# A change to a kernel

A Trainium2 kernel in raw Bass. Each change is traced through the code before it is run; then its result is given, and at the end why.

## The inputs

From the reference program:

~~~python
kernel_name = 'mk_flamingo_gated_d2_seqx_r4_c89df9'
~~~

The reference program's inputs, by name, type and shape:

~~~text
x: float32 [8, 112, 512]
ctx_512: float32 [8, 375, 128]
g_xattn: float32 [2]
g_ffn: float32 [2]
L0_xattn_Wq: float32 [2048, 512]
L0_xattn_w_kc_q: float32 [16, 128, 384]
L0_xattn_w_kc_kv: float32 [16, 128, 128]
L0_xattn_W_qr: float32 [16, 384, 64]
L0_xattn_W_kr: float32 [16, 128, 64]
L0_xattn_Wo: float32 [512, 2048]
L0_ffn_w1: float32 [2048, 512]
L0_ffn_b1: float32 [2048]
L0_ffn_w2: float32 [512, 2048]
L0_ffn_b2: float32 [512]
L1_xattn_Wq: float32 [2048, 512]
L1_xattn_w_kc_q: float32 [16, 128, 384]
L1_xattn_w_kc_kv: float32 [16, 128, 128]
L1_xattn_W_qr: float32 [16, 384, 64]
L1_xattn_W_kr: float32 [16, 128, 64]
L1_xattn_Wo: float32 [512, 2048]
L1_ffn_W0: float32 [2048, 512]
L1_ffn_bias0: float32 [2048]
L1_ffn_W1: float32 [512, 2048]
L1_ffn_bias1: float32 [512]
~~~

## The kernel

This version passes the check below. Parts that the changes do not touch are left out, as marked.

~~~python
from contextlib import ExitStack
import concourse.bass as bass
from concourse import mybir
ALU = mybir.AluOpType
ACT = mybir.ActivationFunctionType
AX_X = mybir.AxisListType.X
F32 = mybir.dt.float32
F16 = mybir.dt.float16
BF16 = mybir.dt.bfloat16
ds = bass.ds
P = 128
B, S, D = 8, 112, 512
L, DC = 375, 128
H, K, DCQ, R = 16, 128, 384, 64
F = 2048
T = B * S
NT = T // P
HALF = T // 2
LC, LP = 3, L // 3
LPAD = L + 1
DK = D // P
QK = DCQ // P
FK = F // P
PAIRS = H // 2
ABS_W = 512
N_ABS = 2 * D * F // (P * ABS_W)
WC = 4
W_SCALE = 64.0
M_SCALE = 1024.0
P_SCALE = 2.0 ** 14
KV_SCALE = 64.0
MAGIC = 1.5 * 2.0 ** 23
EPS = 1e-5
TURN, SCORES, EXPS, NORM = ("T",), ("X",), ("E",), ("N",)
# ... lines 35 to 48 stand in the diff
    [TURN, SCORES, ("S", 2), ("K", 4), ("W", 0)],
    [TURN, SCORES, ("S", 3), ("K", 5), ("M", 0)],
    [TURN, SCORES, ("S", 4), ("K", 6), ("F", 0)],
    [TURN, SCORES, ("S", 5), ("K", 7), ("R", 0), ("Q", 0)],
    [TURN, SCORES, ("S", 6), ("K", 0), ("U", 1)],
# ... lines 54 to 67 stand in the diff
    [TURN, ("S", 2), EXPS, ("K", 4)],
    [TURN, ("S", 3), EXPS, ("K", 5), ("M", 0)],
    [TURN, ("S", 4), EXPS, ("K", 6)],
    [TURN, ("S", 5), EXPS, ("K", 7), ("R", 0), ("Q", 0)],
    [TURN, ("S", 6), EXPS, ("K", 0), ("U", 1)],
# ... lines 73 to 86 stand in the diff
    [SCORES, TURN, ("S", 2), NORM, ("W", 0)],
    [SCORES, TURN, ("S", 3), NORM, ("M", 0)],
    [SCORES, TURN, ("S", 4), NORM],
    [SCORES, TURN, ("S", 5), NORM, ("R", 0), ("Q", 0)],
    [SCORES, TURN, ("S", 6), NORM, ("U", 1)],
    [SCORES, TURN, ("S", 7), NORM],
])
GPSIMD = ([
    [NORM, ("K", 2)],
    [*ropes(2, 2, 1), NORM, ("K", 3)],
    [*ropes(3, 2, 1), NORM, ("K", 4)],
    [NORM, ("K", 5)],
    [NORM, ("K", 6)],
    [*ropes(0, 2, 1), NORM, ("K", 7)],
    [*ropes(1, 2, 1), NORM, ("K", 0)],
    [NORM, ("K", 1)],
], [
    [NORM, ("K", 2)], [NORM, ("K", 3)], [NORM, ("K", 4)], [NORM, ("K", 5)],
    [NORM, ("K", 6)], [NORM, ("K", 7)], [NORM, ("K", 0)], [NORM, ("K", 1)],
])
MARKS = ("X", "T", "E", "N", "H", "L", "V")
SPLIT_KINDS = ("A", "C", "U", "M", "Q", "R")
def flamingo(nc, x_d, out_d, w, tab):
    with ExitStack() as ctx:
# ... lines 111 to 114 left out
        kvT = sb("kvT", [P, 2, B * L], F16)
# ... lines 116 to 134 left out
        def view(region, at, shape, dt):
# ... lines 136 to 139 left out
            v = region[:, at:at + words]
# ... lines 141 to 146 left out
            return v, at + words
        ctx_hi, a = view(arena, 0, [H, T], F16)
        ctx_lo, a = view(arena, a, [H, T], F16)
        u_hi, a = view(arena, a, [H, D], F16)
        u_lo, a = view(arena, a, [H, D], F16)
# ... lines 152 to 162 left out
        wqr, a = view(scratch, a, [QK, 2 * R], F32)
        wkr_hi, a = view(scratch, a, [2 * R], F16)
        wkr_lo, a = view(scratch, a, [2 * R], F16)
        w_sb, a = view(scratch, a, [2 * R], F32)
# ... lines 167 to 176 left out
        prob, a = view(scratch, a, [2, 2, L], F32)
# ... lines 178 to 210 left out
        def load_pair(sp, layer, q, free=None, names=()):
            order = ("qr", "kcq", "wq") if layer == 1 or free is not None else ("wq", "kcq", "qr")
            for n in names or order + ("kckv", "wo"):
                src = w[f"{n}{layer}"][ds(q, 1)]
                if free is not None:
                    free(n)
                if n == "qr":
                    for h in range(2):
                        sp.dma_start(raw_qr[h * R:(h + 1) * R, :],
                                     src[:, :, h, :].rearrange("a p n -> (a p) n"))\
                            .then_inc(raw_sems[layer][n], 16)
                    continue
                dst = {"wq": raw_wq, "kcq": raw_kcq if layer == 0 else raw_kcq[:, 0:2 * DCQ],
# ... lines 224 to 228 left out
                sp.dma_start(dst, src).then_inc(raw_sems[layer][n], 16)
# ... lines 230 to 254 left out
        def norm_apply(dve, m, t, x):
# ... lines 256 to 258 left out
            nc.vector.tensor_scalar(xn_sb[:, t % 2, :], x[:, t, :], n_mv[:, t, 0:1],
                                    n_rstd[:, t:t + 1], ALU.subtract,
# ... lines 261 to 274 left out
        def norm_low(dve, m, t, bank):
            dve.wait_ge(m.high, t + 1)
            nc.vector.tensor_tensor(xnT[:, 1, :, t * P:(t + 1) * P],
                                    ps[:, bank, :].rearrange("p (c n) -> p c n", c=DK),
                                    xnT[:, 0, :, t * P:(t + 1) * P],
                                    ALU.subtract).then_inc(m.low, 1)
# ... lines 281 to 295 left out
        def start_scalar(act):
# ... lines 297 to 302 left out
            act.dma_start(ropeq[0:R, 5, :], tab["ropeq"][R:P, 5, :]).then_inc(s_ropeq, 16)
            act.dma_start(ropeq[R:P, 5, :], tab["ropeq"][0:R, 5, :]).then_inc(s_ropeq, 16)
# ... lines 305 to 360 left out
        def kv_halves(act, b):
            act.wait_ge(kv_turned, b + 1)
            nc.scalar.activation(kvT[:, 0, b * L:(b + 1) * L], ps[:, 6 + b % 2, 0:L],
                                 ACT.Copy).then_inc(kv_high, 1)
        def kvn_high(act, b):
            act.wait_ge(kv_roped, b // 2 + 1)
            nc.scalar.activation(kvn_hi[0:LP, b:b + 2], kvn[0:LP, b:b + 2], ACT.Copy,
                                 scale=KV_SCALE).then_inc(kvn_halved, 1)
        def kvn_low(dve, b):
            dve.wait_ge(kvn_halved, b // 2 + 1)
            nc.vector.scalar_tensor_tensor(
                kvn_lo[0:LP, b:b + 2].rearrange("p b c d -> p (b c d)"),
                kvn[0:LP, b:b + 2].rearrange("p b c d -> p (b c d)"), KV_SCALE,
                kvn_hi[0:LP, b:b + 2].rearrange("p b c d -> p (b c d)"),
                ALU.mult, ALU.subtract).then_inc(kvn_split, 1)
        def kv_lows(dve, b):
            dve.wait_ge(kv_high, b + 1)
            nc.vector.tensor_tensor(kvT[:, 1, b * L:(b + 1) * L], ps[:, 6 + b % 2, 0:L],
                                    kvT[:, 0, b * L:(b + 1) * L],
                                    ALU.subtract).then_inc(kv_low, 1)
        asum = stat[:, 216:248]
        w_absed = sem("ternary_weights_abs")
        abs_loaded = [sem(f"ternary_part_loaded{i}") for i in range(2)]
        def attention(layer):
            groups = [g for slot in TENSOR[layer] for g in slot if g[0] not in MARKS]
            order = [g for g in groups if g[0] not in ("S", "K", "F")]
            groups = [g for g in groups if g[0] != "Q"]
            NG = len(order)
            at = {g: i for i, g in enumerate(order)}
# ... lines 390 to 396 stand in the diff
            split_at = {g: i for i, g in enumerate(split_order)}
            tag = f"l{layer}"
            raw = raw_sems[layer]
            split_hi = sem(f"{tag}_weights_high")
            split_lo = sem(f"{tag}_weights_low")
            group_done = sem(f"{tag}_group_done")
            group_high = sem(f"{tag}_group_high")
            group_out = sem(f"{tag}_group_out")
            rope_add = sem(f"{tag}_rope_sums") if layer == 0 else None
            swapped = sem(f"{tag}_rope_swapped") if layer == 0 else None
            last_add = sem(f"{tag}_rope_last_sums") if layer == 0 else None
            k_done = sem(f"{tag}_k_done")
            k_out = sem(f"{tag}_k_out")
            taken = sem(f"{tag}_taken")
            padded = sem(f"{tag}_padded")
            k_high = sem(f"{tag}_k_high")
            k_ready = sem(f"{tag}_k_ready")
            scores_done = sem(f"{tag}_scores_done")
            max_done = sem(f"{tag}_max_done")
            exp_done = sem(f"{tag}_exp_done")
            recip_done = sem(f"{tag}_recip_done")
            prob_done = sem(f"{tag}_prob_done")
            turn_done = sem(f"{tag}_transposed")
            turn_high = sem(f"{tag}_transposed_high")
            turn_out = sem(f"{tag}_transposed_out")
            sum_done = sem(f"{tag}_weighted_sum")
            sum_high = sem(f"{tag}_sum_high")
            sum_out = sem(f"{tag}_sum_out")
            def nth(q, per, k):
                return q * per + k + 1
            def nth_group(q, g):
                return nth(q, NG, at[g]) + (NG if g in this else 0)
            def nth_split(q, g):
                return nth(q, NS, split_at[g]) + (NS if g in this else 0)
            def batch(p, s, back):
                return (p, s - back) if s >= back else (p - 1, s - back + B)
            def is_batch(p):
# ... lines 434 to 439 stand in the diff
                    return is_batch(batch(p, g[1], 3)[0])
                return is_batch(pair_of(p, g))
            def pair_of(p, g):
                return p if g in this or (g[0] == "K" and g[1] >= 2) else p + 1
            def bank(p, g):
                return ps[:, bank_of[g], :]
            def sums_ps(s):
                return bank(0, ("S", s))[:, 0:2 * S].rearrange("p (h n) -> p h n", h=2)
            def wait_bank(eng, p, g):
                here = [x for x in groups if bank_of[x] == bank_of[g]]
                i = here.index(g) - 1
                while True:
                    it = p if i >= 0 else p - 1
                    if isinstance(it, int) and it < -1:
                        return
                    if runs(it, here[i]):
                        break
                    i -= 1
                last = here[i]
                if last[0] == "S":
                    pair, s = batch(it, last[1], 3)
                    eng.wait_ge(sum_out, nth(pair, B, s))
                elif last[0] == "K":
                    eng.wait_ge(k_out, nth(pair_of(it, last), B, last[1]))
                elif last[0] == "F":
                    eng.wait_ge(group_out, nth_group(pair_of(it, last), ("Q", last[1])))
                else:
                    eng.wait_ge(group_out, nth_group(pair_of(it, last), last))
# ... lines 468 to 470 left out
            c_scale = 1.0 if layer == 0 else 1.0 / M_SCALE
            def pieces(p, g):
                kind, n = g[0], g[1]
                src = bank(p, g)
                if kind == "A":
                    return src[:, 0:HALF], qhk_hi[:, n % 2, :], qhk_lo[:, n % 2, :], 1.0 / W_SCALE
                if kind in ("C", "Q"):
# ... lines 478 to 480 left out
                if kind == "R":
                    return src[:, 0:2 * R], wkr_hi, wkr_lo, W_SCALE
                return src, mq_hi, mq_lo, M_SCALE
            with nc.Block() as block:
                @block.sync
                def _(sp):
                    if layer == 0:
                        start_sync(sp)
                    def swap(p, u):
                        g = ("B", u, 2)
                        if not runs(p, g):
                            return
                        q = pair_of(p, g)
                        sp.wait_ge(group_out, nth_group(q, g))
                        sp.dma_start(turned[0:R, 2, :], unswapped[R:P]).then_inc(swapped, 16)
                        sp.dma_start(turned[R:P, 2, :], unswapped[0:R]).then_inc(swapped, 16)
                    def weights(q, *names):
                        def free(n):
                            if n == "qr":
                                sp.wait_ge(group_done, nth_group(q - 1, ("R", 0)))
                            elif n in ("kckv", "wo"):
                                sp.wait_ge(group_done, nth_group(q - 1, last_u))
                            elif layer == 0:
                                sp.wait_ge(split_lo, nth(q - 1, 2, 0 if n == "wq" else 1))
                            else:
                                sp.wait_ge(group_done,
                                           nth_group(q - 1, ("M" if n == "wq" else "W", 0)))
                        load_pair(sp, layer, q, free, names)
# ... lines 509 to 520 left out
                    if layer == 0:
# ... lines 522 to 530 left out
                def _(pe):
                    def scores(p, s):
                        pe.wait_ge(group_out, nth_group(p, ("C" if layer == 0 else "Q",
# ... lines 534 to 538 left out
                        for i, (a, b) in enumerate(((qr_hi, kr_hi), (qr_hi, kr_lo), (qr_lo, kr_hi))):
                            for hh in range(2):
                                rows = slice(hh * R, (hh + 1) * R)
                                last = nc.tensor.matmul(scores_ps[:, hh, 0:L], a[rows, s, :],
                                                        b[rows, s % 2, 0:L],
                                                        start=(i == 0), stop=(i == 2))
                        last.then_inc(scores_done, 1)
                    def keys(p, g):
                        q, b = pair_of(p, g), g[1]
                        wait_bank(pe, p, g)
                        pe.wait_ge(group_out, nth_group(q, ("R", 0)))
                        if layer == 0 and first(p):
                            pe.wait_ge(kv_low, b + 1)
                        for i, (v, j) in enumerate(((wkr_hi, 0), (wkr_hi, 1), (wkr_lo, 0))):
                            last = nc.tensor.matmul(bank(p, g)[:, 0:L], v,
                                                    kvT[:, j, b * L:(b + 1) * L],
# ... lines 555 to 565 left out
                    def weigh(it, slot):
                        p, s = batch(it, slot, 3)
                        pe.wait_ge(turn_out, nth(p, B, s) + 1)
                        if layer == 0 and isinstance(p, int) and p == 0:
# ... lines 570 to 575 left out
                                last = nc.tensor.matmul(bank(it, ("S", slot))[:, 0:2 * S],
                                                        kv[0:LP, s, c, :],
                                                        pr[0:LP, s % 2, cols],
                                                        start=(c == 0 and i == 0),
                                                        stop=(c == LC - 1 and i == 2))
# ... lines 581 to 591 left out
                    def group(p, g):
# ... lines 593 to 603 left out
                        if layer == 0 and first(p) and g == ("A", 0):
                            pe.wait_ge(n0.low, (HALF + P - 1) // P)
                        if kind == "A":
# ... lines 607 to 612 left out
                        if kind in ("F", "Q"):
                            pe.wait_ge(group_out, nth_group(q, ("M", 0)))
# ... lines 615 to 622 left out
                        if kind == "B":
                            pe.wait_ge(group_out, nth_group(q, ("A", n)))
# ... lines 625 to 631 left out
                        if kind == "C":
                            pe.wait_ge(rope_add, nth(q, 4, 2 * n + 1))
                            pe.wait_ge(last_add, nth(q, 4, 2 * n + 1))
                            pe.wait_ge(group_out, nth_group(q, ("G", 0)))
                            for c in range(QK):
                                for h in range(2):
                                    cols = slice(h * R, (h + 1) * R)
# ... lines 639 to 641 left out
                        if kind == "G":
# ... lines 643 to 646 left out
                        if kind == "R":
                            pe.wait_ge(raw["qr"], nth(q, 1, 0) * 32)
                            last = nc.tensor.transpose(out[:, 0:2 * R], raw_qr[:, DCQ:DCQ + DC],
                                                       eye)
                        if kind == "U":
                            pe.wait_ge(raw["kckv"], nth(q, 1, 0) * 16)
                            pe.wait_ge(raw["wo"], nth(q, 1, 0) * 16)
                            last = nc.tensor.matmul(out, raw_kckv[:, hh, :], raw_wo[:, hh, :],
                                                    start=True, stop=True)
                        if kind == "W":
                            pe.wait_ge(raw["kcq"], nth(q, 1, 0) * 16)
                            pe.wait_ge(group_out, nth_group(q, ("G", 0)))
                            for h in range(2):
                                cols = slice(h * R, (h + 1) * R)
                                for c in range(QK):
                                    at_k = (h * QK + c) * K
                                    last = nc.tensor.matmul(out[:, cols],
                                                            raw_kcq[:, at_k:at_k + K],
                                                            wqr[:, c, cols],
                                                            start=(c == 0), stop=(c == QK - 1))
                        if kind == "M":
                            pe.wait_ge(raw["wq"], nth(q, 1, 0) * 16)
                            pe.wait_ge(group_out, nth_group(q, ("W", 0)))
                            for c in range(DK):
                                for h in range(2):
                                    at_q = h * D + c * P
                                    last = nc.tensor.matmul(
# ... lines 674 to 680 stand in the diff
                                if g[0] == "X":
                                    if is_batch(p):
                                        scores(p, s)
                                elif g[0] == "T":
                                    if is_batch(batch(p, s, 2)[0]):
                                        turn(*batch(p, s, 2))
                                elif g[0] not in MARKS and runs(p, g):
                                    group(p, g)
                            if layer == 0 and first(p):
                                for b in kv_behind.get(s, ()):
# ... lines 691 to 697 stand in the diff
                    pe.wait_ge(group_out, NG)
                    if layer == 0:
                        pe.wait_ge(kv_low, B)
                    iteration(0)
                    with pe.Fori(1, PAIRS - 1) as p:
                        iteration(p)
                    iteration(PAIRS - 1)
                    iteration(PAIRS, range(3))
                @block.scalar
                def _(act):
                    def exps(p, s):
                        act.wait_ge(max_done, nth(p, B, s))
                        act.wait_ge(turn_done, nth(p, B, s))
                        for hh in range(2):
                            last = nc.scalar.activation(
                                prob[0:S, s % 2, hh, :], scores_ps[0:S, hh, 0:L], ACT.Exp,
                                bias=mxn[0:S, s % 2, hh:hh + 1],
                                accum_out=rsum[0:S, s % 2, hh:hh + 1])
                        last.then_inc(exp_done, 1)
                    def turned_out(p, s):
                        act.wait_ge(turn_done, nth(p, B, s) + 2)
                        act.wait_ge(sum_done, nth(p, B, s))
                        nc.scalar.activation(
                            probT_hi[0:LP, s % 2, :].rearrange("p (c n) -> p c n", c=LC),
                            turn_ps[0:LP, :, 0:2 * S], ACT.Copy).then_inc(turn_high, 1)
                    def sums_high(p, s, slot):
                        act.wait_ge(sum_done, nth(p, B, s) + 2)
                        nc.scalar.activation(ctx_hi[:, ds(2 * p, 2), s * S:(s + 1) * S],
                                             sums_ps(slot), ACT.Copy,
                                             scale=1.0 / (P_SCALE * KV_SCALE)).then_inc(sum_high, 1)
                    def keys_out(p, g):
                        q, b = pair_of(p, g), g[1]
                        act.wait_ge(k_done, nth(q, B, b))
                        if not (first(p) or (isinstance(q, int) and q == 0 and b < 2)):
                            act.wait_ge(k_ready, nth(q, B, b - 2))
                        nc.scalar.activation(kr[:, b % 2, 0:L], bank(p, g)[:, 0:L], ACT.Copy,
                                             scale=1.0 / W_SCALE).then_inc(k_out, 1)
                    def group_hi(p, g):
                        if g[0] == "S":
                            sums_high(*batch(p, g[1], 3), g[1])
                        if g[0] == "K":
                            keys_out(p, g)
                        if g[0] not in SPLIT_KINDS:
                            return
                        q = pair_of(p, g)
                        act.wait_ge(group_done, nth_group(q, g))
                        if g[0] == "U":
                            nc.scalar.activation(u_hi[:, ds(2 * q + g[1], 1), :],
                                                 bank(p, g)[:, None, :], ACT.Copy,
                                                 scale=W_SCALE).then_inc(group_high, 1)
# ... lines 748 to 754 stand in the diff
                        if not (isinstance(q, int) and q == 0):
                            act.wait_ge(group_done, nth_group(q - 1, (("A", 3), ("B", 3, 1))[n]))
                        if n == 0:
                            dst, src = wq_hi.rearrange("p c n -> p (c n)"), raw_wq
                        else:
                            dst = kcq_hi
                            src = raw_kcq.rearrange("p (h n) -> p h n", h=2)[:, :, 0:DCQ]
                        nc.scalar.activation(dst, src, ACT.Copy,
                                             scale=W_SCALE).then_inc(split_hi, 1)
                    def iteration(p, slots=range(B)):
                        for s in slots:
                            for g in SCALAR[layer][s]:
                                if g[0] == "T":
                                    if is_batch(batch(p, s, 2)[0]):
                                        turned_out(*batch(p, s, 2))
                                elif g[0] == "E":
                                    if is_batch(p):
                                        exps(p, s)
                                elif g[0] == "H":
                                    if is_batch(p + 1):
                                        weights_high(p + 1, g[1])
                                elif g[0] == "V":
                                    if is_batch(p):
                                        absolute(p, g[1])
                                elif g[0] not in MARKS and runs(p, g):
                                    group_hi(p, g)
                            if layer == 0 and first(p):
                                for b in kv_behind.get(s, ()):
                                    kv_halves(act, b)
                                    if b % 2:
                                        kvn_high(act, b - 1)
                    def load_abs(p, i):
                        act.dma_start(wabs[:, i % 2:i % 2 + 1, :],
                                      w["w12"][ds(p, 1), :, i * ABS_W:(i + 1) * ABS_W]
                                      .rearrange("a p n -> p a n")).then_inc(abs_loaded[i % 2], 16)
                    def absolute(p, i):
                        if not (isinstance(p, int) and p == PAIRS - 1 and i == 3):
                            if not (isinstance(p, int) and p == 0 and i == 0):
                                act.wait_ge(w_absed, 4 * p + i)
                            load_abs(*((p, i + 1) if i < 3 else (p + 1, 0)))
                        act.wait_ge(abs_loaded[i % 2], 32 * p + 16 * (i // 2) + 16)
                        nc.scalar.activation(wabs[:, i % 2, :], wabs[:, i % 2, :], ACT.Abs,
                                             accum_out=asum[:, ds(4 * p + i, 1)])\
                            .then_inc(w_absed, 1)
                    if layer == 0:
                        start_scalar(act)
                        load_abs(0, 0)
# ... lines 802 to 808 stand in the diff
                        iteration(p)
                    iteration(PAIRS - 1)
                    iteration(PAIRS, range(3))
                @block.vector
                def _(dve):
                    def maxima(p, s):
                        dve.wait_ge(scores_done, nth(p, B, s))
                        nc.vector.tensor_reduce(mxn[0:S, s % 2, :], scores_ps[0:S, :, 0:L],
                                                AX_X, ALU.max, negate=True).then_inc(max_done, 1)
                    def reciprocals(p, s):
                        dve.wait_ge(exp_done, nth(p, B, s) + 1)
                        nc.vector.reciprocal(rinv[0:S, s % 2, :],
                                             rsum[0:S, s % 2, :]).then_inc(recip_done, 1)
                    def sums_low(p, s, slot):
                        dve.wait_ge(sum_high, nth(p, B, s))
                        nc.vector.scalar_tensor_tensor(
                            ctx_lo[:, ds(2 * p, 2), s * S:(s + 1) * S], sums_ps(slot),
                            1.0 / (P_SCALE * KV_SCALE),
                            ctx_hi[:, ds(2 * p, 2), s * S:(s + 1) * S],
                            ALU.mult, ALU.subtract).then_inc(sum_out, 1)
                    def rope(p, q, g):
                        _, u, j = g
                        src = bank(p, g)[:, 0:HALF].rearrange("p (b n) -> p b n", b=B // 2)
                        for dst, t in (((roped[:, u % 2, 0], 0), (turned[:, 1], 4)),
                                       ((roped[:, u % 2, 1], 1), (turned[:, 0], 3)),
                                       ((roped[:, u % 2, 2], 2), (unswapped, 5)))[j]:
                            last = nc.vector.tensor_tensor(
                                dst.rearrange("p (b n) -> p b n", b=B // 2), src,
                                ropeq[:, t:t + 1, :].to_broadcast([P, B // 2, S]), ALU.mult)
                        return last
                    def group_lo(p, g):
                        kind, n = g[0], g[1]
                        if kind == "S":
                            sums_low(*batch(p, n, 3), n)
                            return
                        if kind == "K":
                            return
                        q = pair_of(p, g)
                        if kind in SPLIT_KINDS:
                            dve.wait_ge(group_high, nth_split(q, g))
                            if kind == "U":
                                h = ds(2 * q + n, 1)
                                nc.vector.scalar_tensor_tensor(
                                    u_lo[:, h, :], bank(p, g)[:, None, :], W_SCALE, u_hi[:, h, :],
                                    ALU.mult, ALU.subtract).then_inc(group_out, 1)
                            else:
# ... lines 855 to 861 stand in the diff
                            nc.vector.tensor_copy(wqr.rearrange("p c n -> p (c n)"),
                                                  bank(p, g)[:, 0:DCQ]).then_inc(group_out, 1)
                        if kind == "W":
                            nc.vector.tensor_copy(w_sb, bank(p, g)[:, 0:2 * R])\
                                .then_inc(group_out, 1)
                        if kind == "B":
                            if g[2] == 0 and not (first(p) and n == 0):
                                dve.wait_ge(rope_add, nth(q, 4, n - 1))
                            if g[2] == 2 and not (first(p) and n == 0):
                                dve.wait_ge(last_add, nth(q, 4, n - 1))
                            rope(p, q, g).then_inc(group_out, 1)
                    def turned_low(p, s):
                        dve.wait_ge(turn_high, nth(p, B, s))
                        nc.vector.tensor_tensor(
                            probT_lo[0:LP, s % 2, :].rearrange("p (c n) -> p c n", c=LC),
                            turn_ps[0:LP, :, 0:2 * S],
                            probT_hi[0:LP, s % 2, :].rearrange("p (c n) -> p c n", c=LC),
                            ALU.subtract).then_inc(turn_out, 1)
                    def weights_low(q, n):
                        dve.wait_ge(split_hi, nth(q, 2, n))
                        hi, lo, src = ((wq_hi, wq_lo, raw_wq.rearrange("p (c n) -> p c n", c=DK)),
                                       (kcq_hi, kcq_lo, raw_kcq.rearrange(
                                           "p (h n) -> p h n", h=2)[:, :, 0:DCQ]))[n]
                        nc.vector.scalar_tensor_tensor(lo, src, W_SCALE, hi, ALU.mult,
                                                       ALU.subtract).then_inc(split_lo, 1)
                    def iteration(p, slots=range(B)):
                        for s in slots:
                            for g in VECTOR[layer][s]:
                                if g[0] == "X":
                                    if is_batch(p):
                                        maxima(p, s)
                                elif g[0] == "T":
                                    if is_batch(batch(p, s, 2)[0]):
                                        turned_low(*batch(p, s, 2))
                                    if layer == 0 and isinstance(p, int) and p == 0 and s < B // 2:
                                        kvn_low(dve, 2 * s)
                                elif g[0] == "N":
                                    if is_batch(p):
                                        reciprocals(p, s)
                                elif g[0] == "L":
                                    if is_batch(p + 1):
                                        weights_low(p + 1, g[1])
                                elif g[0] not in MARKS and runs(p, g):
                                    group_lo(p, g)
                            if layer == 0 and first(p):
                                for b in kv_behind.get(s, ()):
                                    kv_lows(dve, b)
# ... lines 909 to 915 stand in the diff
                        iteration(p)
                    iteration(PAIRS - 1)
                    iteration(PAIRS, range(3))
                @block.gpsimd
                def _(pool):
                    def add(q, u, second):
                        if second:
                            pool.wait_ge(swapped, nth(q, 4, u) * 32)
                        else:
                            pool.wait_ge(group_out, nth_group(q, ("B", u, 1)))
                        rows = slice(2, 3) if second else slice(0, 2)
                        nc.gpsimd.tensor_tensor(roped[:, u % 2, rows], roped[:, u % 2, rows],
                                                turned[:, rows], ALU.add)\
                            .then_inc(last_add if second else rope_add, 1)
                    def keys_split(q, b):
                        pool.wait_ge(k_out, nth(q, B, b))
                        pool.sem_inc(taken, 1)
                        nc.gpsimd.tensor_copy(kr_hi[:, b % 2, 0:L], kr[:, b % 2, 0:L])\
                            .then_inc(k_high, 1)
                        pool.wait_ge(k_high, nth(q, B, b))
                        nc.gpsimd.tensor_tensor(kr_lo[:, b % 2, 0:L], kr[:, b % 2, 0:L],
                                                kr_hi[:, b % 2, 0:L],
                                                ALU.subtract).then_inc(k_ready, 1)
                    def normalise(p, s):
                        pool.wait_ge(recip_done, nth(p, B, s))
                        pool.sem_inc(taken, 1)
# ... lines 942 to 946 left out
                    def iteration(p, slots=range(B)):
                        for s in slots:
                            for g in GPSIMD[layer][s]:
# ... lines 950 to 952 left out
                                elif g[0] == "B" and runs(p, g):
                                    add(pair_of(p, g), g[1], g[2] == 2)
                                elif g[0] == "K" and runs(p, g):
                                    keys_split(pair_of(p, g), g[1])
                    if layer == 0:
# ... lines 958 to 1005 left out
        def f0_scale_rows(link, lo, hi):
# ... lines 1007 to 1011 left out
            link(nc.vector.tensor_tensor(r, r, part(0), ALU.subtract))
            link(nc.vector.tensor_copy(part(1), r))
            link(nc.vector.tensor_tensor(r, r, part(1), ALU.subtract))
# ... lines 1015 to 1017 left out
        def f0_quantise(link, t, xq):
            link(nc.vector.tensor_scalar(xc[:, t, :], xc[:, t, :], gs[:, t:t + 1], MAGIC, ALU.mult,
                                         ALU.add))
            nc.vector.tensor_scalar(xq, xc[:, t, :], MAGIC, 127.0, ALU.subtract,
# ... lines 1022 to 1025 left out
        def middle():
# ... lines 1027 to 1065 left out
            h_late, a = view(arena, 2 * H * T // 2, [3, F], F32)
            squares_late, a = view(arena, a, [F], F32)
            assert a == 22528
            hq, a = view(arena, H * T // 2, [2, F], BF16)
            hqT, a = view(arena, a, [2, FK, P], BF16)
            xq_late, a = view(arena, a, [NT - N_EARLY, D], BF16)
            assert a <= 2 * H * T // 2
# ... lines 1073 to 1086 left out
            with nc.Block() as block:
# ... lines 1088 to 1101 left out
                def _(pool):
# ... lines 1103 to 1116 left out
                    for i in range(3):
                        if i > 0:
                            nc.gpsimd.tensor_tensor(b1_raw, b1_raw, b1_parts[:, i - 1, :],
                                                    ALU.subtract).then_inc(b1_chain, 1)
# ... lines 1121 to 1142 left out
                def _(dve):
# ... lines 1144 to 1148 left out
                    def add(t):
# ... lines 1150 to 1158 left out
                        nc.vector.tensor_scalar(xc[:, t, :], x_sb[:, t, :], f0_mv[:, t, 0:1],
                                                None, ALU.subtract).then_inc(x_centred, 1)
# ... lines 1161 to 1163 left out
                    def ternary(n):
# ... lines 1165 to 1171 left out
                        nc.vector.scalar_tensor_tensor(wtern[g][:, c, :], wraw[:, n % 2, :],
                                                       nthr[:, g:g + 1], junk[:, 0, :], ALU.is_lt,
                                                       ALU.subtract).then_inc(wused, 1)
# ... lines 1175 to 1200 left out
                    def rounded(t):
# ... lines 1202 to 1204 left out
                        nc.vector.tensor_scalar(hq[:, t % 2, :], h_sb(t), MAGIC, MAGIC,
                                                ALU.add, ALU.subtract).then_inc(hq_done, 1)
# ... lines 1207 to 1217 left out
                    dve.sem_inc(summed, 1)
# ... lines 1219 to 1273 left out
                def _(pe):
                    def project(t):
                        if t >= 2:
                            pe.wait_ge(added, t - 1)
                        for h in range(H):
                            for i, (a, c) in enumerate(((ctx_hi, u_hi), (ctx_hi, u_lo),
                                                        (ctx_lo, u_hi))):
                                last = nc.tensor.matmul(ps[:, 5 + t % 2, :],
                                                        a[:, h, t * P:(t + 1) * P],
                                                        c[:, h, :], start=(h == 0 and i == 0),
                                                        stop=(h == H - 1 and i == 2))
                        last.then_inc(done, 1)
                    def turn_x(t):
# ... lines 1287 to 1290 left out
                        at = 4 * 1024
                        for c in range(DK):
                            nc.tensor.transpose(psb[:, at + c * P:at + (c + 1) * P],
                                                xq(t)[:, c * P:(c + 1) * P], identb[:, :])
                        nc.tensor.transpose(psb[0:6, at + D:at + D + P], f0_rows[:, t, :],
# ... lines 1296 to 1312 left out
                    def turn_h(t):
# ... lines 1314 to 1316 left out
                        for c in range(FK):
                            at = 5 * 1024 + c * P
                            last = nc.tensor.transpose(psb[:, at:at + P],
# ... lines 1320 to 1380 left out
                def _(act):
                    def xqT_out(t):
                        act.wait_ge(xqT_ps, t + 1)
                        at = 4 * 1024
                        nc.scalar.activation(rowT(t), psb[0:6, at + D:at + D + P], ACT.Copy)
                        nc.scalar.activation(xqT(t), psb[:, at:at + D]
# ... lines 1387 to 1455 left out
        def out_projection():
# ... lines 1457 to 1463 left out
            with nc.Block() as block:
# ... lines 1465 to 1472 left out
                def _(pe):
                    def tile(t, b):
                        for h in range(H):
                            for i, (a, c) in enumerate(((ctx_hi, u_hi), (ctx_hi, u_lo),
                                                        (ctx_lo, u_hi))):
                                last = nc.tensor.matmul(ps[:, b, :], a[:, h, ds(t * P, P)],
                                                        c[:, h, :], start=(h == 0 and i == 0),
                                                        stop=(h == H - 1 and i == 2))
# ... lines 1481 to 1493 left out
                def _(dve):
# ... lines 1495 to 1503 left out
                    def low_half(c):
                        dve.wait_ge(high, c + 1)
                        nc.vector.scalar_tensor_tensor(wsplit_lo[:, c, :], wraw[:, c % 2, :],
                                                       W_SCALE, wsplit_hi[:, c, :], ALU.mult,
                                                       ALU.subtract).then_inc(wused, 1)
# ... lines 1509 to 1523 left out
        def ffn1():
# ... lines 1525 to 1539 left out
            with nc.Block() as block:
# ... lines 1541 to 1584 left out
                def _(act):
                    act.preload_act_table(ACT.Gelu)
                    act.wait_ge(s_bias0, 16)
                    act.sem_inc(gelu_done, 4)
# ... lines 1589 to 1606 left out
                def _(dve):
                    dve.sem_inc(rounded, 2)
                    for c in range(WC):
                        dve.wait_ge(high, c + 1)
                        nc.vector.scalar_tensor_tensor(w1_lo[:, c, :], wraw[:, c % 2, :], W_SCALE,
                                                       w1_hi[:, c, :], ALU.mult,
                                                       ALU.subtract).then_inc(w_used, 1)
# ... lines 1614 to 1630 left out
def kernel(**inputs):
# ... lines 1632 to 1639 left out
    order = np.concatenate([q[0:128], q[192:320], q[128:192], q[320:384]])
    swapped = np.concatenate([order[0:256], order[256:384], order[320:384], order[256:320]])
    for n in range(2):
        wq, kcq = i[f"L{n}_xattn_Wq"], i[f"L{n}_xattn_w_kc_q"]
        wqr, wkr = i[f"L{n}_xattn_W_qr"], i[f"L{n}_xattn_W_kr"]
        kckv, wo = i[f"L{n}_xattn_w_kc_kv"], i[f"L{n}_xattn_Wo"]
        if n == 0:
# ... lines 1647 to 1650 left out
            wqr = wqr[:, order, :]
# ... lines 1652 to 1656 left out
        a = np.concatenate([wqr, wkr], axis=1).reshape(PAIRS, 2, DCQ + DC, R)
# ... lines 1658 to 1676 left out
    cq, sq = cos_q.T[order].reshape(QK, P, S), sin_q.T[order].reshape(QK, P, S)
    const = {"ropeq": con((np.concatenate([cq, sq]) / np.float32(W_SCALE)).transpose(1, 0, 2))}
    cos_k, sin_k = table(L, DC)
# ... lines 1680 to 1693 left out
~~~

## The check

Each version is built for the chip and then run in the instruction-level simulator with its race detector on. The run must end, and the outputs must be finite and agree with the reference within bounds. A version can fail by a data race, a semaphore race, a deadlock, NaN or inf, wrong values, a read of memory that it has not written, or a refusal by the build. The simulator fills memory that was never written with NaN and refuses most reads of bytes that still belong to an earlier tile. The race detector takes semaphore waits and drains, with what follows from them, as order. Queue order serves between TensorE's matmuls and transposes, except in the row-tile case below; on another engine it does not order a compute instruction's write after an earlier compute instruction's read, whatever the distance. It also counts as data races, when nothing orders them, two engines on one PSUM bank and 32-partition quadrant, reads included; two matmuls from different row tiles of one tiling mode into one bank and quadrant; and two Pool instructions in which different Q7 cores both read or both write the same 16 partitions, the cores being counted from each operand's start partition. A wait on an engine's compute instruction covers its earlier compute instructions. Most reads of SBUF or PSUM bytes last written under another tensor's name are refused, padding included.

## Change 1, to the kernel above

~~~diff
--- before.py
+++ after.py
@@ -35,14 +35,14 @@
 def ropes(u, *blocks):
     return [("B", u, j) for j in blocks]
 TENSOR = ([
-    [TURN, SCORES, ("A", 2), ("S", 0), ("K", 2), *ropes(2, 2, 0)],
-    [TURN, SCORES, *ropes(2, 1), ("A", 3), ("S", 1), ("K", 3), *ropes(3, 2)],
+    [TURN, SCORES, *ropes(2, 2, 0), ("S", 0), ("K", 2), ("A", 3)],
+    [TURN, SCORES, *ropes(2, 1), ("S", 1), ("K", 3), *ropes(3, 2)],
     [TURN, SCORES, *ropes(3, 0, 1), ("S", 2), ("K", 4), ("U", 0)],
-    [TURN, SCORES, ("S", 3), ("C", 1), ("K", 5)],
-    [TURN, SCORES, ("A", 0), ("G", 0), ("S", 4), ("K", 6), *ropes(0, 2, 0)],
-    [TURN, SCORES, *ropes(0, 1), ("A", 1), ("S", 5), ("K", 7), ("R", 0), *ropes(1, 2)],
+    [TURN, SCORES, ("S", 3), ("A", 0), ("C", 1), ("K", 5)],
+    [TURN, SCORES, *ropes(0, 2, 0), ("G", 0), ("S", 4), ("K", 6), ("A", 1)],
+    [TURN, SCORES, *ropes(0, 1), ("S", 5), ("K", 7), ("R", 0), *ropes(1, 2)],
     [TURN, SCORES, *ropes(1, 0, 1), ("S", 6), ("K", 0), ("U", 1)],
-    [TURN, SCORES, ("S", 7), ("C", 0), ("K", 1)],
+    [TURN, SCORES, ("S", 7), ("A", 2), ("C", 0), ("K", 1)],
 ], [
     [TURN, SCORES, ("S", 0), ("K", 2), ("Q", 1)],
     [TURN, SCORES, ("S", 1), ("K", 3), ("G", 0), ("U", 0)],
@@ -54,14 +54,14 @@
     [TURN, SCORES, ("S", 7), ("K", 1), ("F", 1)],
 ])
 SCALAR = ([
-    [TURN, EXPS, ("A", 2), ("S", 0), ("K", 2), ("V", 0)],
-    [TURN, EXPS, ("A", 3), ("S", 1), ("K", 3), ("V", 1)],
-    [TURN, ("S", 2), EXPS, ("K", 4), ("U", 0), ("H", 0)],
-    [TURN, ("S", 3), EXPS, ("H", 1), ("C", 1), ("K", 5)],
-    [TURN, EXPS, ("A", 0), ("S", 4), ("K", 6), ("V", 2)],
-    [TURN, EXPS, ("A", 1), ("S", 5), ("K", 7), ("R", 0), ("V", 3)],
+    [TURN, EXPS, ("S", 0), ("K", 2), ("A", 3), ("V", 0)],
+    [TURN, EXPS, ("S", 1), ("K", 3), ("H", 0), ("V", 1)],
+    [TURN, ("S", 2), EXPS, ("K", 4), ("U", 0)],
+    [TURN, ("S", 3), EXPS, ("H", 1), ("A", 0), ("C", 1), ("K", 5)],
+    [TURN, EXPS, ("S", 4), ("K", 6), ("A", 1), ("V", 2)],
+    [TURN, EXPS, ("S", 5), ("K", 7), ("R", 0), ("V", 3)],
     [TURN, ("S", 6), EXPS, ("K", 0), ("U", 1)],
-    [TURN, ("S", 7), EXPS, ("C", 0), ("K", 1)],
+    [TURN, ("S", 7), EXPS, ("A", 2), ("C", 0), ("K", 1)],
 ], [
     [TURN, ("S", 0), EXPS, ("K", 2), ("Q", 1)],
     [TURN, ("S", 1), EXPS, ("K", 3), ("U", 0)],
@@ -73,14 +73,14 @@
     [TURN, ("S", 7), EXPS, ("K", 1)],
 ])
 VECTOR = ([
-    [SCORES, TURN, NORM, ("A", 2), ("S", 0), *ropes(2, 2, 0)],
-    [SCORES, TURN, *ropes(2, 1), NORM, ("A", 3), ("S", 1), *ropes(3, 2)],
+    [SCORES, TURN, *ropes(2, 2, 0), NORM, ("S", 0), ("A", 3)],
+    [SCORES, TURN, *ropes(2, 1), NORM, ("S", 1), ("L", 0), *ropes(3, 2)],
     [SCORES, TURN, *ropes(3, 0, 1), ("S", 2), NORM, ("U", 0)],
-    [SCORES, TURN, ("S", 3), NORM, ("L", 0), ("C", 1)],
-    [("L", 1), SCORES, TURN, NORM, ("A", 0), ("G", 0), ("S", 4), *ropes(0, 2, 0)],
-    [SCORES, TURN, *ropes(0, 1), NORM, ("A", 1), ("S", 5), ("R", 0), *ropes(1, 2)],
+    [SCORES, TURN, ("S", 3), NORM, ("A", 0), ("L", 1), ("C", 1)],
+    [SCORES, TURN, *ropes(0, 2, 0), NORM, ("G", 0), ("S", 4), ("A", 1)],
+    [SCORES, TURN, *ropes(0, 1), NORM, ("S", 5), ("R", 0), *ropes(1, 2)],
     [SCORES, TURN, *ropes(1, 0, 1), ("S", 6), NORM, ("U", 1)],
-    [SCORES, TURN, ("S", 7), NORM, ("C", 0)],
+    [SCORES, TURN, ("S", 7), NORM, ("A", 2), ("C", 0)],
 ], [
     [SCORES, TURN, ("S", 0), NORM, ("Q", 1)],
     [SCORES, TURN, ("S", 1), NORM, ("G", 0), ("U", 0)],
@@ -390,7 +390,9 @@
             bank_of = {g: 2 + i % 4 for i, g in enumerate(groups)}
             bank_of.update({("Q", n): bank_of["F", n] for n in range(2) if layer == 1})
             N_THIS = at["C" if layer == 0 else "Q", 1] + 1
-            this = order[:N_THIS]
+            this = [g for g in order[:N_THIS] if g != ("A", 0)]
+            mixed = order[at["A", 0]:N_THIS] if layer == 0 else []
+            N_AHEAD = N_THIS - len(mixed)
             last_u = max((("U", 0), ("U", 1)), key=lambda g: (g in this, at[g]))
             split_order = [g for g in order if g[0] in SPLIT_KINDS]
             NS = len(split_order)
@@ -434,6 +436,8 @@
                 return not isinstance(p, int) or 0 <= p < PAIRS
             def first(p):
                 return isinstance(p, int) and p < 0
+            def counts(p, g):
+                return 1 + any(x != g and g in mixed and not runs(p, x) for x in mixed)
             kv_behind = {5: (0, 1), 6: (2, 3, 4), 7: (5, 6, 7)}
             def runs(p, g):
                 if g[0] == "S":
@@ -674,7 +678,7 @@
                                         out[:, (2 * c + h) * R:(2 * c + h + 1) * R],
                                         raw_wq[:, at_q:at_q + P], w_sb[:, h * R:(h + 1) * R],
                                         start=True, stop=True)
-                        last.then_inc(group_done, 1)
+                        last.then_inc(group_done, counts(p, g))
                     def iteration(p, slots=range(B)):
                         for s in slots:
                             for g in TENSOR[layer][s]:
@@ -691,7 +695,7 @@
                                     kv_turn(pe, b)
                     if layer == 0:
                         start_tensor(pe)
-                    pe.sem_inc(group_done, N_THIS)
+                    pe.sem_inc(group_done, N_AHEAD)
                     pe.sem_inc(turn_done, 2)
                     pe.sem_inc(sum_done, 2)
                     iteration(-1)
@@ -748,7 +752,7 @@
                         else:
                             src, hi, _, scale = pieces(p, g)
                             nc.scalar.activation(hi, src, ACT.Copy, scale=scale)\
-                                .then_inc(group_high, 1)
+                                .then_inc(group_high, counts(p, g))
                     def weights_high(q, n):
                         name = ("wq", "kcq")[n]
                         act.wait_ge(raw[name], nth(q, 1, 0) * 16)
@@ -802,7 +806,7 @@
                     else:
                         act.preload_act_table(ACT.Exp)
                     act.sem_inc(exp_done, 1)
-                    act.sem_inc(group_high, sum(g in split_order for g in this))
+                    act.sem_inc(group_high, sum(g in split_order for g in order[:N_AHEAD]))
                     iteration(-1)
                     iteration(0)
                     with act.Fori(1, PAIRS - 1) as p:
@@ -855,7 +859,7 @@
                                 src, hi, lo, scale = pieces(p, g)
                                 nc.vector.scalar_tensor_tensor(
                                     lo, src, scale, hi, ALU.mult,
-                                    ALU.subtract).then_inc(group_out, 1)
+                                    ALU.subtract).then_inc(group_out, counts(p, g))
                             return
                         dve.wait_ge(group_done, nth_group(q, g))
                         if kind == "G":
@@ -909,7 +913,7 @@
                     if layer == 0:
                         start_vector(dve)
                     dve.sem_inc(turn_out, 1)
-                    dve.sem_inc(group_out, N_THIS)
+                    dve.sem_inc(group_out, N_AHEAD)
                     iteration(-1)
                     iteration(0)
                     with dve.Fori(1, PAIRS - 1) as p:
~~~

### Trace

1. The diff, in its order.
   - TENSOR[0]: A0 moves from slot 4 to 3, A1 stays within 4/5 (now the end of 4), A2 moves from slot 0 to the previous slot 7, and A3 from slot 1 to 0. The ropes of slots 0 and 4 come first. PSUM banks 2 to 5 are dealt anew.
   - SCALAR[0]: the same moves; H0 moves from slot 2 to 1.
   - VECTOR[0]: the same moves; L0 goes to slot 1 and L1 to slot 3.
   - `this` is redefined; `mixed`, `N_AHEAD` and `counts` are new.
   - The increments of `group_done`, `group_high` and `group_out`, and the three initial increments, change.

2. The layer 0 order is now B22 0, B20 1, A3 2, B21 3, B32 4, B30 5, B31 6, U0 7, A0 8, C1 9, B02 10, B00 11, G0 12, A1 13, B01 14, R0 15, B12 16, B10 17, B11 18, U1 19, A2 20, C0 21. NG=22, N_THIS=10, mixed=[A0, C1], N_AHEAD=8. `this` holds indices 0-7 and C1. Layer 1 gets mixed=[] and the conditional never looks up A0 there, so its counts are unchanged.

3. Does the count of `group_done` stay aligned at the edges? Trip -1 starts from 8. A0 (q=0) has `counts` = 2, because C1 at p=-1 does not run: 8 to 10. Its waiters want 0*22+8+1 = 9, met by 10. B02 gives 11, its value, and C0 gives 22, which meets `pe.wait_ge(group_out, NG)`. Trip 0: B22 gives 23 = 0+1+22, A0 (q=1) 31 = 22+9, C1 32 = 10+22. A middle trip has a register p, `runs` is true, and `counts` is 1. Trip 7 starts at 176. A0 (q=8) does not run, and C1 adds 2: 184 to 186, its wanted 154+10+22. Nothing of index above 9 runs afterwards. The alignment holds.

4. Does `group_high` follow? split_order is A3, U0, A0, C1, A1, R0, U1, A2, C0, with NS=9. The initial value is 2 (A3, U0). A0 adds 2, making 4 for a wanted 3; A1 gives 5 = its value; C0 gives 9. In trip 7 C1 brings 74 to 76 = 63+4+9. SCALAR lists the split groups in exactly this order. VECTOR's order is B22, B20, A3, B21, B32, B30, B31, U0, A0, C1, B02, B00, G0, A1, B01, R0, B12, B10, B11, U1, A2, C0, equal to `order`, so `group_out` is aligned too. Each semaphore has one incrementing engine.

5. Can the new A times overwrite `qhk_hi[:, n % 2]` early? A0(p+1) writes half 0 in slot 3; its last readers are the B2 matmuls of slots 0-1. ScalarE waits for `group_done` of A0, issued later on TensorE, where the Trainium skill's TensorE page has matmuls complete in program order. A1 follows B3 (slot 2), A2 (slot 7) follows B0 (4-5), and A3 (slot 0) follows B1 (5-6). VectorE's low half waits for `group_high`. Reads: B22 in trip p wants group_out of A2 at p*22+21, posted in trip p-1; B0 wants p*22+9. Both match.

6. Weights: H0 in slot 1 rewrites `wq_hi` for p+1 after `group_done` of A3(p), which is slot 0, the last A of pair p. A0(p+1) comes in slot 3. L0 waits for `split_hi`, which carries that order to `wq_lo`. H1 waits for B31 of slot 2, and L1 stands before C1 in slot 3 while B02 of slot 4 is the first kcq reader. H0, H1 and L0, L1 keep the order that `nth(q, 2, n)` counts.

7. Banks: groups in sequence take 2 + i%4. Indices: S0 2, K2 3, A3 4, S1 6, K3 7, S2 11, K4 12, S3 14, A0 15, C1 16, K5 17, B02 18, B00 19, G0 20, S4 21, K6 22, A1 23, S5 25, K7 26, S6 31, K0 32, S7 34, A2 35, C0 36, K1 37. `wait_bank` finds for A0 (bank 5) S2; B02 (4) S3; B00 (5) A0; A1 (5) B00; A2 (5) S6; C0 (2) K0; B22 (2) C0; B20 (3) K1; K2 (5) A2; A3 (2) B22. In trip 8 S2 (bank 5) walks past K3, K2 and A2, none run, to S6 of trip 7. Each wait names the last user that ran.

8. Does trip -1 meet start-up use of a bank? A0 now takes bank 5 without a wait_bank, behind `n0.low` >= 4. In the old code A0 took bank 4 and G0 bank 5 at this point, G0 behind that wait plus whatever stands in the left-out lines. The start-up banks are left out, so the printed lines give no conflict. B02, first in bank 4, waits for group_out of A0, posted after `start_vector`.

9. A2 now runs in trip -1 and reads the second half of xnT, tiles 3 to 6, while only A0 has a printed norm wait of 4. Is tile 6 ordered? TensorE has waited on group_out values of A0, B02 and others; VectorE posts these after `start_vector(dve)`, and such a wait covers the engine's earlier work. `norm_low` also waits for the high half. That all seven `norm_low` calls stand in `start_vector` is left out, but no interleaved norm call appears in the printed VectorE iteration.

10. Rope buffers: B22 rewrites roped half 0 after group_done(B22), behind C0 on TensorE; B02 likewise behind C1. `turned` and `unswapped` are held by `rope_add` and `last_add` of n-1: B20 waits for q*4+2, from Pool's slot 6 of the previous trip. Closed.

11. Deadlock: VectorE slot 0 now does B22, B20 before N. These need A2's group_out (previous slot 7), C0, and K1's k_out. Pool's slot 6 adds precede them and need none of slot 0's N. Slot 1: L0 needs H0 behind K3 on ScalarE; K3 needs k_ready of K1 (Pool, previous slot 7) and TensorE's K3, which stands before B32. Slot 4: B02 needs L1 and A0 of slot 3. No cycle among these.

12. L0 now stands before B32 on VectorE. Could SP load raw wq of p+1 only behind swap(p, 3)? The SP iteration is left out; `free("wq")` needs only split_lo of q-1, met a trip earlier. The printed lines show no cycle, yet this remains open.

13. Ranking: no certain fault is found. The riskiest new access is A2's read of the upper xnT half in trip -1, closed by the group_out waits behind `start_vector`; next is the unseen SP order around L0. The forecast is that the version passes.

Verdict before the run: it passes the check (chance of passing: 80 in 100).

### Result

The version passed the check.

## Why change 1 passed

A near version deadlocked:

~~~text
DeadlockException: Deadlock detected!
simulate(): machine quiescent with 30 timeline(s) still parked — deadlock:
  core 0 I-1718: parked on SemWait { wait: SyncWait { sync_type: semaphore, id: 146, ant_name: Some("l0_group_done"), wait_mode: sem_ge_imm, wait_value: Some(14), wait_reg: None }, receive_overhead_ns: 8 }
  core 0 I-219: parked on SemWait { wait: SyncWait { sync_type: semaphore, id: 148, ant_name: Some("l0_group_out"), wait_mode: sem_ge_imm, wait_value: Some(31), wait_reg: None }, receive_overhead_ns: 12 }
[cut]
~~~

From that version to this one (the hunks that bear on the fault; one other is left out):

~~~diff
--- before.py
+++ after.py
@@ -391,5 +391,7 @@
             bank_of.update({("Q", n): bank_of["F", n] for n in range(2) if layer == 1})
             N_THIS = at["C" if layer == 0 else "Q", 1] + 1
-            this = order[:N_THIS]
+            this = [g for g in order[:N_THIS] if g != ("A", 0)]
+            mixed = order[at["A", 0]:N_THIS] if layer == 0 else []
+            N_AHEAD = N_THIS - len(mixed)
             last_u = max((("U", 0), ("U", 1)), key=lambda g: (g in this, at[g]))
             split_order = [g for g in order if g[0] in SPLIT_KINDS]
@@ -435,4 +437,6 @@
             def first(p):
                 return isinstance(p, int) and p < 0
+            def counts(p, g):
+                return 1 + any(x != g and g in mixed and not runs(p, x) for x in mixed)
             kv_behind = {5: (0, 1), 6: (2, 3, 4), 7: (5, 6, 7)}
             def runs(p, g):
@@ -675,5 +679,5 @@
                                         raw_wq[:, at_q:at_q + P], w_sb[:, h * R:(h + 1) * R],
                                         start=True, stop=True)
-                        last.then_inc(group_done, 1)
+                        last.then_inc(group_done, counts(p, g))
                     def iteration(p, slots=range(B)):
                         for s in slots:
@@ -692,5 +696,5 @@
                     if layer == 0:
                         start_tensor(pe)
-                    pe.sem_inc(group_done, N_THIS)
+                    pe.sem_inc(group_done, N_AHEAD)
                     pe.sem_inc(turn_done, 2)
                     pe.sem_inc(sum_done, 2)
@@ -749,5 +753,5 @@
                             src, hi, _, scale = pieces(p, g)
                             nc.scalar.activation(hi, src, ACT.Copy, scale=scale)\
-                                .then_inc(group_high, 1)
+                                .then_inc(group_high, counts(p, g))
                     def weights_high(q, n):
                         name = ("wq", "kcq")[n]
@@ -803,5 +807,5 @@
                         act.preload_act_table(ACT.Exp)
                     act.sem_inc(exp_done, 1)
-                    act.sem_inc(group_high, sum(g in split_order for g in this))
+                    act.sem_inc(group_high, sum(g in split_order for g in order[:N_AHEAD]))
                     iteration(-1)
                     iteration(0)
@@ -856,5 +860,5 @@
                                 nc.vector.scalar_tensor_tensor(
                                     lo, src, scale, hi, ALU.mult,
-                                    ALU.subtract).then_inc(group_out, 1)
+                                    ALU.subtract).then_inc(group_out, counts(p, g))
                             return
                         dve.wait_ge(group_done, nth_group(q, g))
@@ -910,5 +914,5 @@
                         start_vector(dve)
                     dve.sem_inc(turn_out, 1)
-                    dve.sem_inc(group_out, N_THIS)
+                    dve.sem_inc(group_out, N_AHEAD)
                     iteration(-1)
                     iteration(0)
~~~

The place most likely to break is trip -1. ("A", 0) now stands just before ("C", 1), where `order[:N_THIS]` (10 groups) takes in both. `this = [g for g in order[:N_THIS] if g != ("A", 0)]` makes `pair_of(-1, ("A", 0))` equal 0, so it runs. `N_AHEAD` is 8, and `counts` returns 2 because ("C", 1) does not run, so `group_done` goes from 8 to 10. `group_out` does the same and meets B02's wait for 0*22+8+1 = 9.

The near version kept A0 in `this`. In trip -1 its pair was then -1, so it did not run. For pair 0, `nth_group` added NG: 9+22 = 31. `pe.wait_ge(group_out, nth_group(q, ("A", n)))` is thus the `l0_group_out` wait for 31. From 10, the 12 later groups could reach only 22. The `l0_group_done` wait for 14 is likely ScalarE's for ("A", 1), index 13, with `group_done` left at 10. The message names no engines.

In trip 7 the roles swap: A0 does not run and ("C", 1) adds 2, 184 to 186. The rule comes from the code: a group's pair, its runs and its semaphore values must agree.

On a chip. No chip run of this version is shown, and a pass in the simulator leaves that open.

The trace in hindsight. The forecast was right. Step 3 decided it by counting both edge trips; step 4 did so for `group_high`.

Step 5 is false in "B0 wants p*22+9": in trip p, B02 serves pair p+1 and wants (p+1)*22+9, which is 9 in trip -1 and 31 in trip 0.

Steps 8, 9 and 12 rested on left-out lines: start-up banks, norm calls and which half A2 reads, and SP's order. The pass settles for the simulator that none of them races or hangs.

To carry over. When a software-pipelined schedule moves a group to another trip, recompute for the first and last trips which pair it serves, whether it runs, and whether the counted increments reach each waiter's value.
